# A change to a kernel

A Trainium2 kernel in raw Bass. Each change is traced through the code before it is run; then its result is given, and at the end why.

## The inputs

From the reference program:

~~~python
kernel_name = 'mk_xattn_ffn_d1_seqx_r4_c2f571'
~~~

The reference program's inputs, by name, type and shape:

~~~text
x: float32 [8, 512, 512]
ctx_2048: float32 [8, 64, 512]
itok_Sx4_0_63: int32 [512, 4]
L0_xattn_desc_router: float32 [64, 512]
L0_xattn_W_q: float32 [512, 512]
L0_xattn_b_q: float32 [512]
L0_ffn_Wg: float32 [8, 512]
L0_ffn_W1: float32 [1792, 512]
L0_ffn_W2: float32 [512, 1792]
L0_ffn_W3: float32 [1792, 512]
L0_ffn_A1: float32 [8, 32, 512]
L0_ffn_B1: float32 [8, 1792, 32]
L0_ffn_A2: float32 [8, 32, 1792]
L0_ffn_B2: float32 [8, 512, 32]
L0_ffn_A3: float32 [8, 32, 512]
L0_ffn_B3: float32 [8, 1792, 32]
~~~

## The kernel

This version passes the check below. Parts that the changes do not touch are left out, as marked.

~~~python
import concourse.bass as bass
from concourse import mybir
from contextlib import ExitStack
P = 128
B, S, H, F = 8, 512, 512, 1792
N, TOK = 64, 4
E, R = 8, 32
ER = E * R
KC = H // P
TT = S // P
FC = F // P
PAIRS = FC // 2
# ... lines 13 to 18 left out
PURE = 2 * (FIRST_FINE - MIXED)
FINE = 2 * (B - FIRST_FINE)
HALF = E // 2
# ... lines 22 to 25 left out
SLOT_WIN = ((0, 1, 0, 0, 2, 2, 10, 11), (2, 3, 10, 12, 10, 12, 12, 13))
# ... lines 27 to 31 left out
C_HOT, C_PAIR = 0, 2 * E
C_RW, C_RS, C_NB, C_ID = 2 * E + 4, 2 * E + 6, 2 * E + 7, 2 * E + 8
TABLE = 32
UPB, DNB, LORA = 2 * KC * P, H, 2 * 2 * P
RING = 5
# ... lines 37 to 122 left out
EX = E + 1
WS = N + EX
GROUPS = ((0, 4), (4, 6), (6, 7), (7, 8))
POOLED = 2
GROUP_IN = {hi: g for g, (lo, hi) in enumerate(GROUPS[:-1])}
PAD = 8
def group_of(g):
    lo, hi = GROUPS[g]
# ... lines 131 to 133 left out
def squares_b_at(b):
    return 2 * TT * (b + 2) - 2 if b < B - 2 else TT * (B + b + 1)
# ... lines 136 to 152 left out
def build(nc, io, out):
    def dram(name, shape, dt=f32):
        return nc.dram_tensor(name, shape, dt, kind="Internal").ap()
# ... lines 156 to 160 left out
    hot_scr, rw_scr = dram("hot_scr", (B, C_RW, S), bf16), dram("rw_scr", (B, 2, S))
    with ExitStack() as ctx:
# ... lines 163 to 166 left out
        def sem(name):
            return ctx.enter_context(nc.semaphore(name))
        def bank(name):
            return ctx.enter_context(nc.psum_tensor(name, [P, 512], f32))
        ident = sb("ident", [P, P])
        A_sel = sb("A_sel", [P, 2, 2, KC, 2, P], f32r)
        B2_sel = sb("B2_sel", [P, 2, 2, H], f32r)
        upb, upl = [sb("upb0", [P, 2, 2, H], f32r)], [sb("upl0", [P, 2, 2, 2, P], f32r)]
        acc, tab = [sb("acc0", [P, TT, H])], pair("tab", [P, TT, TABLE])
        xn, xs = pair("xn", [P, H]), sb("xs", [P, KC, S])
        sel_t, hot_t = sb("sel_t", [TABLE, S]), sb("hot_t", [TABLE, S], bf16)
        spread = sb("spread", [2 * E, 4, P], bf16)
# ... lines 179 to 185 left out
        with ExitStack() as early:
            def fr(name, shape, dt=f32):
                return sb(name, shape, dt, early)
            desc_nat, wg_nat, bq_nat = fr("desc_nat", [N, H]), fr("wg_nat", [E, H]), fr("bq_nat", [KC, P])
            wq_nat, bq_col, bq_wide = fr("wq_nat", [P, KC, H]), fr("bq_col", [P, KC]), fr("bq_wide", [P, KC, P])
            desc_t = fr("desc_t", [P, KC, N])
            ctx_t = fr("ctx_t", [P, KC, B * N])
            w_score, cw = fr("w_score", [P, KC, P]), fr("cw", [N, B * EX])
            ctx_in = fr("ctx_in", [N, B, H])
            tok_i, tok_f = fr("tok_i", [P, TT, TOK], i32), fr("tok_f", [P, TT, TOK])
            member, hit = fr("member", [P, TT, N]), fr("hit", [P, TT, N])
            penalty = fr("penalty", [P, TT, N])
            row = [fr(f"row{r}", [P, TT, H]) for r in range(RING)]
# ... lines 199 to 205 stand in the diff
            v_a, ln_a, nt_a = fr("v_a", [P, B, TT]), fr("ln_a", [P, B, TT]), fr("nt_a", [P, B, TT])
            v_b, ln_b, nt_b = fr("v_b", [P, B, TT]), fr("ln_b", [P, B, TT]), fr("nt_b", [P, B, TT])
            rs_a = fr("rs_a", [P, B, TT])
# ... lines 209 to 211 left out
            gp_b, eg_b = fr("gp_b", [P, B, TT]), fr("eg_b", [P, B, TT])
            den, w_two = fr("den", [P, TT, 1]), fr("w_two", [P, TT, 2])
            xg, lg = fr("xg", [P, B, TT, EX]), fr("lg", [P, TT, EX])
# ... lines 215 to 239 left out
            iota_set, iota_exp, iota_cls = fr("iota_set", [P, N]), fr("iota_exp", [P, E]), fr("iota_cls", [P, NCLASS])
# ... lines 241 to 263 left out
        xt_hi, xt_lo = sb("xt_hi", [P, KC, S], f32r), sb("xt_lo", [P, KC, S], f32r)
        am_hi, am_lo = sb("am_hi", [P, 2, 2, 2, S], f32r), sb("am_lo", [P, 2, 2, 2, S], f32r)
        mask = pair("mask", [P, 2, 2, S], bf16)
        rw = sb("rw", [P, 2, S])
        gate0, gate1 = pair("gate0_", [P, S]), pair("gate1_", [P, S])
        p_hi, p_lo = pair("p_hi", [P, S], f32r), pair("p_lo", [P, S], f32r)
        q_hi, q_lo = pair("q_hi", [P, S], f32r), pair("q_lo", [P, S], f32r)
        s_hi, s_lo = pair("s_hi", [P, S], f32r), pair("s_lo", [P, S], f32r)
        s_raw = sb("s_raw", [P, S])
        acc.append(sb("acc1", [P, TT, H]))
        g_acc = sb("g_acc", [P, 2, 2, S])
        def a_nat(m, a):
            return row[3][:, m * 2 + a, :]
        def up_from(c):
            return row[0][:, :, :].rearrange("p i c -> p (i c)")[:, 0:UPB + LORA] if c == 1 else up_nat
        def dn_from(c):
            return row[1][:, :, :].rearrange("p i c -> p (i c)")[:, 0:DNB + ER] if c == 1 else dn_nat
        def b2_nat(k):
            return row[4][:, :, :].rearrange("p i c -> p (i c)")[:, k * ER:(k + 1) * ER]
        xA, xA2, xB, xB2 = bank("xA"), bank("xA2"), bank("xB"), bank("xB2")
# ... lines 284 to 290 stand in the diff
        turn_bank = (dp[0], dp[1], dp[2], dp[0])
        consts, desc_in, wq_in, tok_in = sem("consts"), sem("desc_in"), sem("wq_in"), sem("tok_in")
        a_in, b2_in, wg_in, ctx_in_s = sem("a_in"), sem("b2_in"), sem("wg_in"), sem("ctx_loaded")
        x_in = [sem(f"x_in{r}") for r in range(RING)]
        desc_ready, desc_done = sem("desc_ready"), sem("desc_done")
        sw_ready, sw_done, sum_ready, sum_done = sem("sw_ready"), sem("sw_done"), sem("sum_ready"), sem("sum_done")
        ctx_ready, ctx_done, cw_ready, cw_done = sem("ctx_ready"), sem("ctx_done"), sem("cw_ready"), sem("cw_done")
        order, order_z = sem("order"), sem("order_z")
        sq, ln_done = sem("sq"), sem("ln_done")
# ... lines 300 to 306 stand in the diff
        m2_done, rank_ready, pos_done, scat = sem("m2_done"), sem("rank_ready"), sem("pos_done"), sem("scat")
        cnt_ready, idx_done = sem("cnt_ready"), sem("idx_done")
        small_t, small_hi, small_lo = sem("small_t"), sem("small_hi"), sem("small_lo")
# ... lines 310 to 323 left out
        x1_out, cls_zero = sem("x1_out"), sem("cls_zero")
# ... lines 325 to 339 left out
        xr = io["x"].rearrange("b (i p) h -> b p i h", p=P)
        out_rows = out.rearrange("b s h -> (b s) h")
        @block.sync
        def _(sp):
            def load_x(b):
                r = b % RING
                if b >= RING:
                    sp.wait_ge(x1_out, 16 * (b - RING + 1))
# ... lines 348 to 353 stand in the diff
                    sp.dma_start(up_nat[:, col:col + H], io[name][rows, :]).then_inc(up_one_in if c == 1 else up_nat_in, 16)
                for name, col in (("B1", 2 * H), ("B3", 2 * H + ER)):
                    sp.dma_start(up_nat[:, col:col + ER].rearrange("p (e r) -> p e r", e=E),
                                 io[name][:, rows, :].rearrange("e f r -> f e r")).then_inc(up_one_in if c == 1 else up_nat_in, 16)
            def load_dn_nat(c):
                rows, dn_nat = slice(c * P, (c + 1) * P), dn_from(c)
                sp.dma_start(dn_nat[:, 0:H].rearrange("p (k f) -> p k f", k=KC),
                             io["W2"][:, rows].rearrange("(k p) f -> p k f", p=P)).then_inc(dn_one_in if c == 1 else dn_nat_in, 16)
                sp.dma_start(dn_nat[:, H:H + ER].rearrange("p (a f) -> p a f", a=2),
                             io["A2"].rearrange("e r f -> (e r) f")[:, rows].rearrange("(a p) f -> p a f", p=P))\
# ... lines 364 to 366 left out
            def store_up(c):
# ... lines 368 to 372 left out
                for to, at in ((slice(0, P), slice(0, P)), (slice(P, WRAP), slice(0, WRAP - P))):
# ... lines 374 to 415 left out
            def load_up_lora(b, c):
                j = c % 2
                sp.wait_ge(x3b, b * FC + c - 1)
                for u, s in HALVES:
                    to = flat(up_tile(j, u, s)).rearrange("p s m f -> p (s m f)")
                    if fine(b):
                        src = up_windows[c, bass.ds(window_of(b, u, s), 2), :, :].rearrange("o r x -> (o r) x")
# ... lines 423 to 430 left out
            def load_dn(b, g):
                sp.wait_ge(dp_ready, dp_o(b, g - 1, 0 if ending(b, g) else TT) if g else DP_AT[b])
                for j in range(2):
# ... lines 434 to 436 left out
                    for u, s in HALVES:
                        to = flat(dn_tile(j, u, s)).rearrange("p s c -> p (s c)")
                        if fine(b):
                            src = dnw_scr[2 * g + j, window_of(b, u, s), :, :, :].rearrange("p s r -> p (s r)")
                            sp.dma_start(to[:, 0:P], src).then_inc(dn_in[j], 16)
                        else:
                            sp.dma_start(to, dnl_scr[2 * g + j, tile_of(b, u, s), :, :]).then_inc(dn_in[j], 16)
            def load_selected(b):
# ... lines 445 to 451 left out
                if fine(b):
                    sp.wait_ge(dp_ready, DP_AT[b])
                    for u, s in HALVES:
                        to = flat(B2_sel[:, u, :, :]).rearrange("p s c -> p (s c)")[s * P // 2:(s + 1) * P // 2, :]
                        src = b2_windows[bass.ds(window_of(b, u, s), 2), :, :].rearrange("o r x -> (o r) x")
                        sp.dma_start(to, src).then_inc(bs_in, 16)
            sp.dma_start(wq_nat[:, :, :], io["W_q"].rearrange("(k p) d -> p k d", p=P)).then_inc(wq_in, 16)
            for b in range(RING):
                load_x(b)
                if b == 0:
                    sp.dma_start(ctx_in[:, :, :], io["ctx"].rearrange("b n h -> n b h")).then_inc(ctx_in_s, 16)
# ... lines 463 to 468 left out
            for b in range(B):
                sp.wait_ge(x1_done, TT * (b + 1))
                sp.dma_start(x1_scr[b * S:(b + 1) * S, :].rearrange("(i p) h -> p i h", p=P), row[b % RING][:, :, :])\
# ... lines 472 to 485 stand in the diff
            sp.wait_ge(wt_ready, W_AT[0, 2] + 1)
            load_up_nat(2)
            sp.wait_ge(wt_ready, W_AT[0, 4] + 1)
            load_dn_nat(2)
            sp.wait_ge(small_lo, 6)
# ... lines 491 to 524 left out
        def _(pool):
# ... lines 526 to 535 left out
            def step(ins):
                steps[0] += 1
                ins.then_inc(class_step, 1)
# ... lines 539 to 609 left out
            def gather_rows(b):
                if b:
                    pool.wait_ge(ids_done, b + 1)
                else:
                    pool.wait_ge(x1_out, 16 * B)
# ... lines 615 to 627 left out
            def load_masks(b):
# ... lines 629 to 631 left out
                for s in range(2):
                    for x in range(2):
                        if fine(b):
                            src = hot_scr[b, C_PAIR + 2 * s:C_PAIR + 2 * s + 2, :]
                            pool.dma_start(mask[b % 2][x * P // 2:(x + 1) * P // 2, s, 0, :],
                                           src.unsqueeze(1).to_broadcast([2, R, S])).then_inc(mask_in, 16)
                        else:
                            src = hot_scr[b, s * E + x * HALF:s * E + (x + 1) * HALF, :]
                            pool.dma_start(mask[b % 2][:, s, x, :],
                                           src.unsqueeze(1).to_broadcast([HALF, R, S])).then_inc(mask_in, 16)
# ... lines 642 to 662 left out
            pool.memset(ident[:, :], 0.0).then_inc(consts, 1)
# ... lines 664 to 667 left out
            pool.memset(w_score[:, :, :], 0.0).then_inc(consts, 1)
            pool.memset(tri[:, :], 1.0).then_inc(consts, 1)
            pool.wait_ge(consts, 5)
            pool.memset(w_score[:, :, WS - 1:WS], 1.0 / H).then_inc(consts, 1)
# ... lines 672 to 734 left out
        def _(pe):
            def product(dst, operands, start):
# ... lines 737 to 743 left out
                for y, (lhs, rhs) in enumerate(passes):
                    mm = pe.matmul(dst, lhs, rhs, start=start and y == 0, stop=y == len(passes) - 1,
                                   skip_group_check=True)
                return mm
            def rows_front(b):
                pe.wait_ge(x_in[b % RING], 64 * (b // RING + 1))
                for i in range(TT):
                    if b == 1:
                        pe.wait_ge(ctx_done, i + 1)
                    elif b >= 2:
                        pe.wait_ge(x1_done, TT * (b - 2) + (i + 1))
                    for k in range(KC):
                        mm = pe.transpose(pt[i][:, k * P:(k + 1) * P], row[b % RING][:, i, k * P:(k + 1) * P],
# ... lines 757 to 776 stand in the diff
                if b:
                    pe.wait_ge(wdt_done, b)
                for i in range(TT):
                    mm = pe.transpose(p_wd[0:N, i * P:(i + 1) * P], wd[:, i, :], ident[:, :])
                mm.then_inc(wdt_ready, 1)
            def mixture(b):
                pe.wait_ge(wdt_done, b + 1)
                if b < B - 1:
                    pe.wait_ge(rows_done, TT * (b + 1) + TT)
# ... lines 786 to 788 left out
            def turn_context():
                pe.wait_ge(ctx_in_s, 16)
                pe.wait_ge(rows_done, TT)
                for k in range(KC):
                    for b in range(B):
                        mm = pe.transpose(pt[k][:, b * N:(b + 1) * N], ctx_in[:, b, k * P:(k + 1) * P],
                                          ident[0:N, 0:N])
                    mm.then_inc(ctx_ready, 1)
            def context_products():
                for b in range(B):
                    for k in range(KC):
                        mm = pe.matmul(p_misc[0:N, b * EX:(b + 1) * EX], ctx_t[:, k, b * N:(b + 1) * N],
                                       w_score[:, k, N:WS], start=(k == 0), stop=(k == KC - 1))
                mm.then_inc(cw_ready, 1)
            def mixture_logits(b):
# ... lines 804 to 806 left out
                groups = sum(1 for t in GROUP_IN if t < b)
                if groups:
                    pe.wait_ge(rank_read, groups)
# ... lines 810 to 813 left out
            def ranks(g):
                first, n = group_of(g)
                pe.wait_ge(m2_done, g + 1)
# ... lines 817 to 823 stand in the diff
                pe.matmul(dst, tri[:, :], c3[g][:, PAD:PAD + n, :], start=True, stop=False)
                pe.matmul(dst, ones[:, :], m2[:, first:first + n, :], start=False, stop=True).then_inc(rank_ready, 1)
            pe.wait_ge(consts, 3)
            pe.wait_ge(desc_in, 32)
            for k in range(KC):
                pe.transpose(p_misc[:, k * N:(k + 1) * N], desc_nat[:, k * P:(k + 1) * P], ident[0:N, 0:N])
            pe.transpose(p_misc[:, KC * N:KC * N + KC], bq_nat[:, :], ident[0:KC, 0:KC])
            pe.wait_ge(wg_in, 16)
            for k in range(KC):
                mm = pe.transpose(p_misc[:, 384 + k * E:384 + (k + 1) * E], wg_nat[:, k * P:(k + 1) * P],
                                  ident[0:E, 0:E])
# ... lines 835 to 837 left out
            for d in range(KC):
                for k in range(KC):
                    pe.matmul(p_sc[:, d * N:(d + 1) * N], wq_nat[:, k, d * P:(d + 1) * P], desc_t[:, k, :],
                              start=(k == 0), stop=(k == KC - 1))
            for k in range(KC):
                mm = pe.matmul(p_tok[:, 0:N], bq_wide[:, k, :], desc_t[:, k, :], start=(k == 0), stop=(k == KC - 1))
# ... lines 844 to 846 left out
            for k in range(KC):
                mm = pe.matmul(p_wd[:, 0:N + E], ones[:, :], w_score[:, k, 0:N + E], start=(k == 0),
                               stop=(k == KC - 1))
            mm.then_inc(sum_ready, 1)
            pe.wait_ge(sum_done, 1)
# ... lines 852 to 863 stand in the diff
                mixture(b)
                if b == 0:
# ... lines 866 to 888 stand in the diff
                if u == 2:
                    cols = [2 * H + m * ER + t * P for t in range(2) for m in range(2)]
                else:
                    at = H if u in (1, 4) else 0
                    cols = [at + q * P for q in range(W_WIDTH[u] // P)]
                src = up_from(c) if u < 3 else dn_from(c)
                for n, q in enumerate(cols):
                    mm = pe.transpose(dst[:, n * P:(n + 1) * P], src[:, q:q + P], ident[:, :])
                mm.then_inc(wt_ready, 1)
            for n, (c, u) in enumerate(W_ORDER[:W_FIRST]):
                if c == 1:
                    pe.wait_ge(up_one_in if u < 3 else dn_one_in, 64 if u < 3 else 32)
# ... lines 901 to 910 stand in the diff
                if u == 4 and 6 <= c <= 9:
                    pe.wait_ge(xst_done, TT + c - 5)
                elif u == 4 and c in (2, 10):
# ... lines 914 to 922 left out
                piece(made_in(c, u), u, w_bank(u))
            def turn_rows(b, i, dst):
                pe.wait_ge(xr_done, TT * b + (i + 1))
                for k in range(KC):
                    mm = pe.transpose(dst[:, k * P:(k + 1) * P], xn[i % 2][:, k * P:(k + 1) * P], ident[:, :])
                mm.then_inc(xst_ready, 1)
            def turn_table(b):
                if b:
                    pe.wait_ge(tab_in, 16 * TT * b)
                for i in range(TT):
                    if b == 0:
                        pe.wait_ge(tab_first[i], 16)
                    mm = pe.transpose(fb[0:TABLE, i * P:(i + 1) * P], tab[b % 2][:, i, :], ident[:, :])
# ... lines 936 to 939 left out
            def lora(b, j, m, s, dst):
                if b < MIXED:
                    return product(dst[:, :], [(upl[j][:, t, 0, m, :], upl[j][:, t, 1, m, :], am_hi[:, m, s, t, :],
# ... lines 943 to 957 left out
            def a_tile(b, t):
                dst = dp_tile(dp_a(b, t))
# ... lines 960 to 983 left out
            def down_g(b, g):
                k = dp_pair(b, g)
                for s, t in parts(b):
                    hi, lo = (q_hi, q_lo) if s else (p_hi, p_lo)
                    dst = dp_tile(k)
# ... lines 989 to 1002 left out
            def down_o(b, g, i):
                dst = dp_tile(dp_o(b, g, i))
# ... lines 1005 to 1010 left out
            def finish_o(b, i):
                c = slice(i * P, (i + 1) * P)
                dst = dp[dp_bank(dp_o(b, PAIRS - 1, i))]
# ... lines 1014 to 1039 left out
            def x1_base(b, c):
# ... lines 1041 to 1047 left out
                product(xA[:, :], base(j, 0), True).then_inc(x1base, 1)
            def chunk(b, c):
# ... lines 1050 to 1058 left out
                product(xB[:, :], base(j, 1), True).then_inc(x3base, 1)
# ... lines 1060 to 1075 left out
                lora(b, j, 0, 0, xA).then_inc(x1a, 1)
                lora(b, j, 0, 1, xA2).then_inc(x1b, 1)
# ... lines 1078 to 1080 left out
                lora(b, j, 1, 0, xB).then_inc(x3a, 1)
                lora(b, j, 1, 1, xB2).then_inc(x3b, 1)
# ... lines 1083 to 1085 left out
                    down_os(b, PAIRS - 2)
                weights_at(b, c, 3)
                weights_at(b, c, 4)
            turn_table(0)
# ... lines 1090 to 1095 stand in the diff
            for i in range(TT):
                if i == 3:
                    pe.wait_ge(xt_ready, 1)
                turn_rows(0, i, turn_bank[i])
# ... lines 1100 to 1122 left out
        def _(act):
            squared, logs = [0], [0]
            def squares(src, out):
                n = squared[0]
                if n >= 4:
                    act.wait_ge(sq, n - 3)
                act.activation(junk[n % 4][:, :], src, ACT.Square, accum_out=out).then_inc(sq, 1)
                squared[0] += 1
            def squares_a(b, some):
                act.wait_ge(x_in[b % RING], 64 * (b // RING + 1))
                for i in some:
                    squares(row[b % RING][:, i, :], ssq_a[:, b, i:i + 1])
            def squares_b(b):
                for i in range(TT):
                    act.wait_ge(x1_done, TT * b + (i + 1))
                    squares(row[b % RING][:, i, :], ssq_b[:, b, i:i + 1])
            def inverse_root(b, v, ln, rs, ready, done):
                act.wait_ge(ready, b + 1)
                act.activation(ln[:, b, :], v[:, b, :], ACT.Ln).then_inc(ln_done, 1)
                logs[0] += 1
                act.wait_ge(ln_done, logs[0])
# ... lines 1144 to 1159 stand in the diff
            def take_weights(b):
                act.wait_ge(wdt_ready, b + 1)
                if b:
                    act.wait_ge(cwg_ready, b)
                act.activation(wd_t[:, :], p_wd[0:N, :], ACT.Copy).then_inc(wdt_done, 1)
            act.dma_start(desc_nat[:, :], io["desc"]).then_inc(desc_in, 16)
            act.dma_start(bq_nat[:, :], io["b_q"].rearrange("(k p) -> k p", p=P)).then_inc(desc_in, 16)
            act.dma_start(wg_nat[:, :], io["Wg"]).then_inc(wg_in, 16)
            act.dma_start(tok_i[:, :, :], io["tok"].rearrange("(i p) k -> p i k", p=P)).then_inc(tok_in, 16)
# ... lines 1169 to 1175 stand in the diff
            squares_a(1, (0, 1))
            inverse_root(0, v_a, ln_a, rs_a[:, 0, :], ve_a, rs_a_s)
# ... lines 1178 to 1184 stand in the diff
                    inverse_root(b + 1, v_a, ln_a, rs_a[:, b + 1, :], ve_a, rs_a_s)
                if b + 2 < B:
                    squares_a(b + 2, (0, 1))
                if b:
                    expo(b - 1, gp_b, eg_b, gap_b, eg_b_s, 1.0)
# ... lines 1190 to 1193 left out
                if b + 2 < B:
                    take_rows(b + 2, (2, 3))
                if b < B - 1:
# ... lines 1197 to 1212 stand in the diff
                if c >= 2:
                    act.wait_ge(up_out[j] if u < 3 else dn_out[j], 16 * (UP_STORES if u < 3 else DN_STORES) * (c // 2))
                if u < 2:
                    dst, s = upb[j][:, u, 0, :], src[:, 0:H]
                elif u == 2:
                    dst = upl[j][:, :, 0, :, :]
                    s = src[:, :].rearrange("p (t m c) -> p t m c", t=2, m=2)
                elif u == 3:
                    dst, s = dnb[j][:, 0, :], src[:, 0:DNB]
                else:
                    dst, s = dnl[j][:, :, 0, :], src[:, 0:ER].rearrange("p (t c) -> p t c", t=2)
                act.activation(dst, s, ACT.Copy).then_inc(whi, 1)
            def weights_at(b, c, u):
                if b == 0 and stands(c, u):
                    piece_hi(w_piece(c, u), c + 1 if u < 3 else c, u, w_bank(u))
# ... lines 1228 to 1241 left out
            def take_turned(b, i, src):
# ... lines 1243 to 1245 left out
                act.activation(xs[:, :, i * P:(i + 1) * P], src[:, :].rearrange("p (k t) -> p k t", k=KC), ACT.Copy)\
                   .then_inc(xst_done, 1)
            def take_table(b):
# ... lines 1249 to 1254 left out
                act.activation(hot_t[:, :], fb[0:TABLE, :], ACT.Copy).then_inc(selt_done, 1)
                act.activation(sel_t[:, :], fb[0:TABLE, :], ACT.Copy).then_inc(selt_done, 1)
            def xt_split(b):
                for k in range(KC):
                    act.activation(xt_hi[:, k, :], xs[:, k, :], ACT.Copy).then_inc(xt_hi_done, 1)
            def masked_hi(b):
                units = masked_units(b)
                if fine(b):
                    for t, m, s, x in units:
                        rows = stack(m)[0]
                        act.wait_ge(dp_free, dp_a(b, t) + 1)
                        act.activation(am_hi[rows, m, s, 0, :], xn[t][rows, :], ACT.Copy).then_inc(amh, 1)
                    for t, m, s, x in units:
                        rows, again = stack(m)
                        act.activation(am_hi[again, m, s, 0, :], xn[t][rows, :], ACT.Copy).then_inc(am_two, 1)
                    return
                for n, (t, m, s, x) in enumerate(units):
                    act.wait_ge(am_raw, UNIT_AT[b] + n + 1)
                    act.activation(am_hi[:, m, s, x, :], xn[n % 2][:, :], ACT.Copy).then_inc(amh, 1)
            def highs(b, c):
# ... lines 1275 to 1279 left out
                act.activation(p_hi[j][:, :], gate0[j][:, :], ACT.Copy).then_inc(ph, 1)
                act.wait_ge(q_done, n + 1)
                act.activation(q_hi[j][:, :], gate1[j][:, :], ACT.Copy).then_inc(qh, 1)
# ... lines 1283 to 1287 left out
                act.activation(s_words(b, c)[0], s_raw[:, :], ACT.Copy).then_inc(sh, 1)
# ... lines 1289 to 1300 left out
            def chunk(b, c):
# ... lines 1302 to 1305 left out
                act.activation(xA2[:, :], xA[:, :], ACT.Copy).then_inc(seed1, 1)
# ... lines 1307 to 1310 left out
                act.activation(xB2[:, :], xB[:, :], ACT.Copy).then_inc(seed3, 1)
# ... lines 1312 to 1320 left out
                act.activation(gate0[j][:, :], xA[:, :], ACT.Silu).then_inc(silu0, 1)
                act.wait_ge(x1b, n + 1)
                act.activation(gate1[j][:, :], xA2[:, :], ACT.Silu).then_inc(silu1, 1)
                weights_at(b, c, 2)
                prepare_next(b + 1, c)
                if c != FC - 2 or not late(b):
                    highs(b, c)
                if not soon(b, c):
# ... lines 1329 to 1335 stand in the diff
            for i in range(TT):
                act.wait_ge(xst_ready, i + 1)
                act.activation(xt_hi[:, :, i * P:(i + 1) * P], turn_bank[i][:, :].rearrange("p (k t) -> p k t", k=KC),
                               ACT.Copy).then_inc(xst_done, 1)
# ... lines 1340 to 1342 left out
            for b in range(B):
# ... lines 1344 to 1347 left out
                for x in range(1 if fine(b) else 2):
                    act.wait_ge(g_done, gs_at(b) + (x + 1))
                    act.activation(p_hi[x][:, :], g_acc[:, 0, x, :], ACT.Copy).then_inc(gh, 1)
        @block.vector
        def _(v):
            count = [0]
            def link(ins):
                count[0] += 1
                ins.then_inc(order, 1)
                v.wait_ge(order, count[0])
            def wide(ap, shape):
                return ap.to_broadcast(shape)
            def allowed_sets():
# ... lines 1361 to 1363 left out
                sets = wide(iota_set[:, :].unsqueeze(1), [P, TT, N])
                for k in range(TOK):
                    one = wide(tok_f[:, :, k:k + 1], [P, TT, N])
# ... lines 1367 to 1369 left out
                link(v.tensor_scalar(penalty[:, :, :], member[:, :, :], 1.0, FAR, ALU.subtract, ALU.mult))
            def variance(b, mean, ssq, vv, nt, at, ve):
                link(v.scalar_tensor_tensor(nt[:, b, :], mean, -1.0, mean, ALU.mult, ALU.mult))
                v.wait_ge(sq, at)
                link(v.scalar_tensor_tensor(vv[:, b, :], ssq[:, b, :], 1.0 / H, nt[:, b, :], ALU.mult, ALU.add))
                v.tensor_scalar(vv[:, b, :], vv[:, b, :], EPS, None, ALU.add).then_inc(ve, 1)
            def newton(b, vv, nt, rs, done):
                v.wait_ge(done, b + 1)
# ... lines 1378 to 1392 stand in the diff
                if b:
                    means_b(b - 1)
                for i in range(TT):
                    ins = v.max(top_a[:, i, :], sc[:, i, :])
                link(ins)
                v.tensor_tensor(gp_a[:, b, :], top_a[:, :, 1], top_a[:, :, 0], ALU.subtract).then_inc(gap_a, 1)
                for i in range(TT):
                    ins = v.max_index(ix_a[:, i, :], top_a[:, i, :], sc[:, i, :])
                link(ins)
                link(v.tensor_copy(ixf_a[:, :, :], ix_a[:, :, 0:2]))
            def mixture_weights(b):
                sets = wide(iota_set[:, :].unsqueeze(1), [P, TT, N])
                for s in range(2):
                    v.tensor_tensor(oh[:, s, :, :], sets, wide(ixf_a[:, :, s:s + 1], [P, TT, N]), ALU.is_equal)
# ... lines 1407 to 1411 left out
                for s in range(2):
                    ins = v.tensor_tensor(oh[:, s, :, :], oh[:, s, :, :], wide(w_two[:, :, s:s + 1], [P, TT, N]),
                                          ALU.mult)
                link(ins)
# ... lines 1416 to 1418 left out
            def residual(b):
                x = row[b % RING]
                for i in range(TT):
                    v.wait_ge(mix_ready, TT * b + (i + 1))
                    v.tensor_tensor(x[:, i, :], pt[i][:, :], x[:, i, :], ALU.add).then_inc(x1_done, 1)
            def means_b(b):
                v.wait_ge(cwg_ready, b + 1)
                link(v.tensor_tensor(lg[:, :, :], p_misc[:, 0:TT * EX].rearrange("p (i e) -> p i e", i=TT),
                                     xg[:, b, :, :], ALU.add))
                v.sem_inc(cwg_done, 1)
                variance(b, lg[:, :, E], ssq_b, v_b, nt_b, squares_b_at(b), ve_b)
            def best_experts(b):
                k = b * TT
                rs = tbl[:, k:k + TT, C_RS]
                for i in range(TT):
                    ins = v.max(top_b[:, i, :], lg[:, i, 0:E])
                link(ins)
                for i in range(TT):
                    ins = v.max_index(ix_b[:, i, :], top_b[:, i, :], lg[:, i, 0:E])
# ... lines 1438 to 1441 left out
                v.tensor_tensor(gp_b[:, b, :], gp_b[:, b, :], rs, ALU.mult).then_inc(gap_b, 1)
                link(v.scalar_tensor_tensor(tbl[:, k:k + TT, C_NB], lg[:, :, E], -1.0, rs, ALU.mult, ALU.mult))
            def classes(g):
                k, n = group_of(g)
                every = slice(k, k + n)
                if g == POOLED:
                    v.wait_ge(m2_done, POOLED)
# ... lines 1449 to 1488 left out
            def slot_weights(g):
# ... lines 1490 to 1493 left out
                v.wait_ge(eg_b_s, (k + n) // TT)
# ... lines 1495 to 1503 left out
            def positions(g):
# ... lines 1505 to 1509 left out
                v.sem_inc(rank_read, 1)
# ... lines 1511 to 1532 left out
            def plan():
# ... lines 1534 to 1552 left out
                for w, (lo, hi) in enumerate(((0, 2), (2, 6), (6, 8))):
                    ins = v.tensor_scalar(pure8[:, lo:hi], before8[:, lo:hi], end3[:, w:w + 1], -1.0, ALU.subtract, ALU.mult)
# ... lines 1555 to 1560 left out
            def plan_pure():
# ... lines 1562 to 1565 left out
                for s in range(2):
                    ins = v.tensor_scalar(tsel[:, s, :], sub_no[:, 0:PURE], sum3[:, 2 - s:3 - s], None, ALU.is_ge)
                ins.then_inc(idx_done, 1)
            def plan_fine():
# ... lines 1570 to 1573 left out
                for s in range(2):
# ... lines 1575 to 1579 left out
                    ins = v.tensor_scalar(window[:, s, :], moved[:, 0:FINE], float(SLOT_WIN[s][0]), None, ALU.add)
                ins.then_inc(idx_done, 1)
            v.wait_ge(desc_ready, 1)
            v.tensor_copy(desc_t[:, :, :], p_misc[:, 0:KC * N].rearrange("p (k n) -> p k n", k=KC))
            link(v.tensor_copy(bq_col[:, :], p_misc[:, KC * N:KC * N + KC]))
            v.wait_ge(consts, 6)
            v.tensor_copy(w_score[:, :, N:N + E], p_misc[:, 384:384 + KC * E].rearrange("p (k n) -> p k n", k=KC))
            for k in range(KC):
                ins = v.tensor_scalar(bq_wide[:, k, :], ones[:, :], bq_col[:, k:k + 1], None, ALU.mult)
            ins.then_inc(desc_done, 1)
            allowed_sets()
            v.wait_ge(sw_ready, 1)
            v.tensor_copy(w_score[:, :, 0:N], p_sc[:, 0:KC * N].rearrange("p (k n) -> p k n", k=KC))\
             .then_inc(sw_done, 1)
            v.tensor_tensor(penalty[:, :, :], wide(p_tok[:, 0:N].unsqueeze(1), [P, TT, N]), penalty[:, :, :], ALU.add)\
             .then_inc(bias_used, 1)
            v.wait_ge(sum_ready, 1)
            v.scalar_tensor_tensor(w_score[:, :, 0:N + E], wide(p_wd[:, 0:N + E].unsqueeze(1), [P, KC, N + E]), -1.0 / H,
                                   w_score[:, :, 0:N + E], ALU.mult, ALU.add).then_inc(sum_done, 1)
            v.wait_ge(consts, 16 + len(c3 + pf + pf_p))
            means_a(0)
            for b in range(B):
# ... lines 1602 to 1605 left out
                if b - 1 in GROUP_IN:
                    if GROUP_IN[b - 1] < POOLED:
                        slot_weights(GROUP_IN[b - 1])
                    positions(GROUP_IN[b - 1])
                if b:
# ... lines 1611 to 1618 stand in the diff
            means_b(B - 1)
            positions(2)
            best_experts(B - 1)
            classes(3)
# ... lines 1623 to 1625 left out
            def small_lo_part(u):
                v.wait_ge(small_hi, u + 1)
                if u < 4:
                    at = (slice(None), u // 2, u % 2)
# ... lines 1630 to 1636 stand in the diff
                j = c % 2
                if u < 2:
                    t, s = upb[j][:, u, :, :], src[:, 0:H]
                    h, lo = t[:, 0, :], t[:, 1, :]
                elif u == 2:
                    h, lo = upl[j][:, :, 0, :, :], upl[j][:, :, 1, :, :]
                    s = src[:, :].rearrange("p (t m c) -> p t m c", t=2, m=2)
                elif u == 3:
                    h, lo, s = dnb[j][:, 0, :], dnb[j][:, 1, :], src[:, 0:DNB]
                else:
                    h, lo = dnl[j][:, :, 0, :], dnl[j][:, :, 1, :]
                    s = src[:, 0:ER].rearrange("p (t c) -> p t c", t=2)
                v.tensor_tensor(lo, s, h.bitcast(f32), ALU.subtract).then_inc(wlo, 1)
            def weights_at(b, c, u):
                if b == 0 and stands(c, u):
                    piece_lo(w_piece(c, u), c + 1 if u < 3 else c, u, w_bank(u))
# ... lines 1653 to 1661 left out
            def masked_fine(b):
# ... lines 1663 to 1666 left out
                for n, (t, m, s, x) in enumerate(masked_units(b)):
# ... lines 1668 to 1671 left out
            def masked(b):
# ... lines 1673 to 1684 left out
                for n, (t, m, s, x) in enumerate(units):
                    src = dp[dp_bank(dp_a(b, t))]
# ... lines 1687 to 1711 left out
            def g_adds(b, g):
                for x in range(len(parts(b))):
                    k = dp_pair(b, g) + x
                    v.wait_ge(dp_ready, k + 1)
                    if g:
                        ins = v.tensor_tensor(g_cell(b, x), dp[dp_bank(k)][:, :], g_cell(b, x), ALU.add)
                    else:
                        ins = v.tensor_copy(g_cell(b, x), dp[dp_bank(k)][:, :])
                    ins.then_inc(dp_free, 1)
# ... lines 1721 to 1725 left out
            def lows(b, c):
# ... lines 1727 to 1734 left out
                hi, lo = s_words(b, c)
                v.tensor_tensor(lo, s_raw[:, :], hi.bitcast(f32), ALU.subtract).then_inc(sl, 1)
            def chunk(b, c):
# ... lines 1738 to 1761 left out
                v.tensor_tensor(gate0[j][:, :], xB[:, :], gate0[j][:, :], ALU.mult).then_inc(p_done, 1)
# ... lines 1763 to 1766 left out
                v.tensor_tensor(gate1[j][:, :], xB2[:, :], gate1[j][:, :], ALU.mult).then_inc(q_done, 1)
# ... lines 1768 to 1784 left out
                weights_at(b, c, 4)
                if c == 2 and b < B - 1:
                    take_ids(b + 1)
# ... lines 1788 to 1797 stand in the diff
            for i in range(TT):
                v.wait_ge(xst_done, i + 1)
                at = (slice(None), slice(None), slice(i * P, (i + 1) * P))
# ... lines 1801 to 1806 left out
            for b in range(B):
# ... lines 1808 to 1815 left out
                if fine(b):
                    for s in range(2):
                        for x in range(2):
                            src, to = slice(x * P // 2, (x + 1) * P // 2), slice(s * P // 2, (s + 1) * P // 2)
                            v.tensor_tensor(g_acc[to, int(x != s), 1, :], g_acc[src, s, 0, :], mask[b % 2][src, s, 0, :],
# ... lines 1821 to 1843 left out
def kernel(**inputs):
# ... lines 1845 to 1849 left out
    arrays, io = {}, {}
    for name, short in _INS.items():
        a = _np.ascontiguousarray(inputs[name])
        arrays[f"in_{name}"] = a
        io[short] = nc.dram_tensor(f"in_{name}", a.shape, _mybir.dt.from_np(a.dtype), kind="ExternalInput").ap()
# ... lines 1855 to 1858 left out
~~~

## The check

Each version is built for the chip and then run in the instruction-level simulator with its race detector on. The run must end, and the outputs must be finite and agree with the reference within bounds. A version can fail by a data race, a semaphore race, a deadlock, NaN or inf, wrong values, a read of memory that it has not written, or a refusal by the build. The simulator fills memory that was never written with NaN and refuses most reads of bytes that still belong to an earlier tile.

## Change 1, to the kernel above

~~~diff
--- before.py
+++ after.py
@@ -199,7 +199,7 @@
             tbl = fr("tbl", [P, B * TT, TABLE])
             zeros = fr("zeros", [P, NCLASS * AREA // P * TABLE // 8])
             junk = [fr(f"junk{r}", [P, H]) for r in range(4)]
-            xs_f, sc_t = fr("xs_f", [P, KC, S]), fr("sc_t", [P, S])
+            xs_f = fr("xs_f", [P, KC, S])
             sc, oh = fr("sc", [P, TT, N]), fr("oh", [P, 2, TT, N])
             wd, wd_t = fr("wd", [P, TT, N]), fr("wd_t", [N, S])
             ssq_a, ssq_b = fr("ssq_a", [P, B, TT]), fr("ssq_b", [P, B, TT])
@@ -284,7 +284,8 @@
         dp = [bank(f"dp{i}") for i in range(3)]
         fb = bank("fb")
         pt, p_sc, p_tok, p_wd, p_misc = (xA, xA2, xB, xB2), dp[0], dp[1], dp[2], fb
-        small_bank = (xA, xA2, xB, xB2)
+        small_bank = (xA, xA2, xB, xB2, p_sc, p_tok)
+        score_bank = (p_sc, p_tok)
         rank_bank = (p_misc, p_misc, p_sc, p_tok)
         def w_bank(u):
             return fb if u == 4 else dp[2]
@@ -300,7 +301,7 @@
         ve_a, ve_b, rs_a_s, rs_b_s = sem("ve_a"), sem("ve_b"), sem("rs_a_done"), sem("rs_b_done")
         bias_used, rank_read = sem("bias_used"), sem("rank_read")
         rows_ready, rows_done = sem("rows_ready"), sem("rows_done")
-        sct_ready, sct_done, tok_ready, tok_done = sem("sct_ready"), sem("sct_done"), sem("tok_ready"), sem("tok_done")
+        tok_ready, tok_done = sem("tok_ready"), sem("tok_done")
         gap_a, gap_b, eg_a_s, eg_b_s = sem("gap_a"), sem("gap_b"), sem("eg_a_done"), sem("eg_b_done")
         wd_done, wdt_ready, wdt_done = sem("wd_done"), sem("wdt_ready"), sem("wdt_done")
         mix_ready, x1_done, cwg_ready, cwg_done = sem("mix_ready"), sem("x1_done"), sem("cwg_ready"), sem("cwg_done")
@@ -348,6 +349,16 @@
                     sp.wait_ge(sq, squares_b_at(b - RING))
                 for i in range(TT):
                     sp.dma_start(row[r][:, i, :], xr[b, :, i, :]).then_inc(x_in[r], 16)
+            def load_small():
+                sp.wait_ge(x1_out, 16 * RING)
+                sp.wait_ge(sq, squares_b_at(RING - 1))
+                for m, name in enumerate(("A1", "A3")):
+                    sp.dma_start(row[3][:, m * 2:(m + 1) * 2, :],
+                                 io[name].rearrange("e r h -> (e r) h").rearrange("(a p) h -> p a h", p=P))\
+                      .then_inc(a_in, 16)
+                for k in range(KC):
+                    sp.dma_start(b2_nat(k).rearrange("p (e r) -> p e r", e=E),
+                                 io["B2"][:, k * P:(k + 1) * P, :].rearrange("e p r -> p e r")).then_inc(b2_in, 16)
             def load_up_nat(c):
                 rows, up_nat = slice(c * P, (c + 1) * P), up_from(c)
                 for name, col in (("W1", 0), ("W3", H)):
@@ -472,14 +483,9 @@
                   .then_inc(x1_out, 16)
                 if b + RING < B:
                     load_x(b + RING)
+                if b == RING:
+                    load_small()
             sp.wait_ge(x1_out, 16 * B)
-            for m, name in enumerate(("A1", "A3")):
-                sp.dma_start(row[3][:, m * 2:(m + 1) * 2, :],
-                             io[name].rearrange("e r h -> (e r) h").rearrange("(a p) h -> p a h", p=P))\
-                  .then_inc(a_in, 16)
-            for k in range(KC):
-                sp.dma_start(b2_nat(k).rearrange("p (e r) -> p e r", e=E),
-                             io["B2"][:, k * P:(k + 1) * P, :].rearrange("e p r -> p e r")).then_inc(b2_in, 16)
             sp.wait_ge(sq, squares_b_at(6))
             load_up_nat(1)
             load_dn_nat(1)
@@ -757,20 +763,14 @@
                                           ident[:, :])
                     mm.then_inc(rows_ready, 1)
             def scores(b):
-                for x in range(2):
-                    pe.wait_ge(rows_done, TT * b + 2 * (x + 1))
-                    if b:
-                        pe.wait_ge(sct_done, b)
-                    c = slice(x * 2 * P, (x + 1) * 2 * P)
+                if b >= 2:
+                    pe.wait_ge(tok_done, b - 1)
+                for i in range(TT):
+                    pe.wait_ge(rows_done, TT * b + (i + 1))
+                    dst = score_bank[b % 2][:, i * P:i * P + WS]
                     for k in range(KC):
-                        mm = pe.matmul(p_sc[:, c], w_score[:, k, :], xs_f[:, k, c], start=(k == 0), stop=(k == KC - 1))
-                mm.then_inc(sct_ready, 1)
-            def scores_back(b):
-                pe.wait_ge(sct_done, b + 1)
-                if b:
-                    pe.wait_ge(tok_done, b)
-                for i in range(TT):
-                    mm = pe.transpose(p_tok[:, i * P:(i + 1) * P], sc_t[:, i * P:(i + 1) * P], ident[:, :])
+                        mm = pe.matmul(dst, xs_f[:, k, i * P:(i + 1) * P], w_score[:, k, 0:WS], start=(k == 0),
+                                       stop=(k == KC - 1))
                 mm.then_inc(tok_ready, 1)
             def weights_front(b):
                 pe.wait_ge(wd_done, b + 1)
@@ -817,7 +817,7 @@
                 if g < 2:
                     pe.wait_ge(cwg_done, GROUPS[g][1] + 1)
                 elif g == 2:
-                    pe.wait_ge(sct_done, B)
+                    pe.wait_ge(tok_done, B - 1)
                 else:
                     pe.wait_ge(tok_done, B)
                 dst = rank_bank[g][:, P:P + n * NCLASS]
@@ -852,12 +852,10 @@
             scores(0)
             turn_context()
             pe.wait_ge(bias_used, 1)
-            scores_back(0)
             for b in range(B):
                 if b < B - 1:
                     rows_front(b + 1)
                     scores(b + 1)
-                    scores_back(b + 1)
                 if b - 1 in GROUP_IN:
                     ranks(GROUP_IN[b - 1])
                 weights_front(b)
@@ -866,23 +864,22 @@
                     context_products()
                 mixture_logits(b)
             ranks(2)
+            pe.wait_ge(a_in, 32)
+            pe.wait_ge(x1_done, TT * B)
+            for u in range(4):
+                for k in range(KC):
+                    mm = pe.transpose(small_bank[u][:, k * P:(k + 1) * P], a_nat(u % 2, u // 2)[:, k * P:(k + 1) * P],
+                                      ident[:, :])
+                mm.then_inc(small_t, 1)
             ranks(3)
             pe.wait_ge(wdt_done, B)
             pe.matmul(p_wd[:, 0:NCLASS], ones[:, :], m2[:, B * TT, :], start=True, stop=True)\
               .then_inc(cnt_ready, 1)
-            pe.wait_ge(a_in, 32)
-            for u in range(4):
-                x, m = u // 2, u % 2
-                pe.wait_ge(x1_done, TT * B)
-                for k in range(KC):
-                    mm = pe.transpose(small_bank[u % 4][:, k * P:(k + 1) * P], a_nat(m, x)[:, k * P:(k + 1) * P],
-                                      ident[:, :])
-                mm.then_inc(small_t, 1)
             pe.wait_ge(b2_in, 64)
             for x in range(2):
-                pe.wait_ge(small_lo, x + 1)
+                pe.wait_ge(rank_read, 3 + x)
                 for k in range(KC):
-                    mm = pe.transpose(small_bank[x][:, k * P:(k + 1) * P], b2_nat(k)[:, x * P:(x + 1) * P],
+                    mm = pe.transpose(small_bank[4 + x][:, k * P:(k + 1) * P], b2_nat(k)[:, x * P:(x + 1) * P],
                                       ident[:, :])
                 mm.then_inc(small_t, 1)
             def piece(c, u, dst):
@@ -901,10 +898,10 @@
                 else:
                     pe.wait_ge(up_nat_in if u < 3 else dn_nat_in, 64 if u < 3 else 32)
                 if n < 4:
-                    pe.wait_ge(small_lo, 3 + n)
+                    pe.wait_ge(small_lo, 1 + n)
                 else:
                     pe.wait_ge(wlo, n - 3)
-                piece(c, u, small_bank[(2 + n) % 4])
+                piece(c, u, small_bank[n % 4])
             def weights_at(b, c, u):
                 if b or not stands(c, u):
                     return
@@ -1090,6 +1087,7 @@
             pe.wait_ge(spread_made, 3)
             pe.wait_ge(selt_done, 1)
             pe.wait_ge(wlo, W_FIRST)
+            pe.wait_ge(small_lo, 6)
             for x in range(4):
                 pe.matmul(small_bank[x][:, :], spread[:, x, :], hot_t[0:2 * E, :], start=True, stop=True)\
                   .then_inc(mask_made, 1)
@@ -1144,16 +1142,11 @@
                 act.activation(rs, ln[:, b, :], ACT.Exp, scale=-0.5).then_inc(done, 1)
             def take_rows(b, some):
                 if b:
-                    act.wait_ge(sct_ready, b)
+                    act.wait_ge(tok_ready, b)
                 for i in some:
                     act.wait_ge(rows_ready, TT * b + (i + 1))
                     act.activation(xs_f[:, :, i * P:(i + 1) * P], pt[i][:, :].rearrange("p (k t) -> p k t", k=KC),
                                    ACT.Copy).then_inc(rows_done, 1)
-            def take_scores(b):
-                act.wait_ge(sct_ready, b + 1)
-                if b:
-                    act.wait_ge(tok_ready, b)
-                act.activation(sc_t[:, :], p_sc[:, :], ACT.Copy).then_inc(sct_done, 1)
             def expo(b, gp, eg, ready, done, scale):
                 act.wait_ge(ready, b + 1)
                 act.activation(eg[:, b, :], gp[:, b, :], ACT.Exp, scale=scale).then_inc(done, 1)
@@ -1169,7 +1162,6 @@
             act.preload_act_table_set("natural_log_exp_and_others")
             squares_a(0, range(TT))
             take_rows(0, range(TT))
-            take_scores(0)
             for k in range(KC):
                 act.wait_ge(ctx_ready, k + 1)
                 act.activation(ctx_t[:, k, :], pt[k][:, :], ACT.Copy).then_inc(ctx_done, 1)
@@ -1178,7 +1170,6 @@
             take_rows(1, range(TT))
             expo(0, gp_a, eg_a, gap_a, eg_a_s, SCALE)
             squares_a(1, (2, 3))
-            take_scores(1)
             for b in range(B):
                 take_weights(b)
                 if b < B - 1:
@@ -1197,16 +1188,15 @@
                     expo(b + 1, gp_a, eg_a, gap_a, eg_a_s, SCALE)
                 if b + 2 < B:
                     squares_a(b + 2, (2, 3))
-                    take_scores(b + 2)
-            expo(B - 1, gp_b, eg_b, gap_b, eg_b_s, 1.0)
             for u in range(4):
                 x, m = u // 2, u % 2
                 act.wait_ge(small_t, u + 1)
                 act.activation(A_sel[:, x, m, :, 0, :], small_bank[u][:, :].rearrange("p (k c) -> p k c", k=KC),
                                ACT.Copy).then_inc(small_hi, 1)
+            expo(B - 1, gp_b, eg_b, gap_b, eg_b_s, 1.0)
             for x in range(2):
                 act.wait_ge(small_t, 5 + x)
-                act.activation(B2_sel[:, x, 0, :], small_bank[x][:, :], ACT.Copy).then_inc(small_hi, 1)
+                act.activation(B2_sel[:, x, 0, :], small_bank[4 + x][:, :], ACT.Copy).then_inc(small_hi, 1)
             def piece_hi(n, c, u, src):
                 act.wait_ge(wt_ready, n + 1)
                 j = c % 2
@@ -1329,7 +1319,7 @@
                     weights_at(b, c, 3)
                 weights_at(b, c, 4)
             for n, (c, u) in enumerate(W_ORDER[:W_FIRST]):
-                piece_hi(n, c, u, small_bank[(2 + n) % 4])
+                piece_hi(n, c, u, small_bank[n % 4])
             take_table(0)
             normal_row(0, 0)
             normal_row(0, 1)
@@ -1378,15 +1368,16 @@
                 link(v.scalar_tensor_tensor(nt[:, b, :], rs, -0.5, rs, ALU.mult, ALU.mult))
                 link(v.tensor_tensor(nt[:, b, :], nt[:, b, :], vv[:, b, :], ALU.mult))
                 link(v.scalar_tensor_tensor(rs, nt[:, b, :], 1.5, rs, ALU.add, ALU.mult))
-            seen = p_tok[:, :].rearrange("p (i n) -> p i n", i=TT)
+            def seen(b):
+                return score_bank[b % 2][:, :].rearrange("p (i n) -> p i n", i=TT)
             def means_a(b):
                 v.wait_ge(tok_ready, b + 1)
-                link(v.tensor_copy(xg[:, b, :, :], seen[:, :, N:WS]))
+                link(v.tensor_copy(xg[:, b, :, :], seen(b)[:, :, N:WS]))
                 variance(b, xg[:, b, :, E], ssq_a, v_a, nt_a, squares_a_at(b), ve_a)
             def best_sets(b):
                 newton(b, v_a, nt_a, rs_a[:, b, :], rs_a_s)
                 for i in range(TT):
-                    ins = v.scalar_tensor_tensor(sc[:, i, :], seen[:, i, 0:N], rs_a[:, b, i:i + 1], penalty[:, i, :],
+                    ins = v.scalar_tensor_tensor(sc[:, i, :], seen(b)[:, i, 0:N], rs_a[:, b, i:i + 1], penalty[:, i, :],
                                                  ALU.mult, ALU.add)
                 link(ins)
                 v.sem_inc(tok_done, 1)
@@ -1611,8 +1602,9 @@
                     best_experts(b - 1)
                 if GROUP_IN.get(b, 0) >= POOLED:
                     classes(GROUP_IN[b])
+                residual(b)
+                if GROUP_IN.get(b, 0) >= POOLED:
                     slot_weights(GROUP_IN[b])
-                residual(b)
                 if b == 0:
                     v.wait_ge(cw_ready, 1)
                     v.tensor_copy(cw[:, :], p_misc[0:N, 0:B * EX]).then_inc(cw_done, 1)
@@ -1630,7 +1622,7 @@
                     h, lo = A_sel[at + (slice(None), 0)], A_sel[at + (slice(None), 1)]
                     src = small_bank[u][:, :].rearrange("p (k c) -> p k c", k=KC)
                 else:
-                    h, lo, src = B2_sel[:, u - 4, 0, :], B2_sel[:, u - 4, 1, :], small_bank[u - 4][:, :]
+                    h, lo, src = B2_sel[:, u - 4, 0, :], B2_sel[:, u - 4, 1, :], small_bank[u][:, :]
                 v.tensor_tensor(lo, src, h.bitcast(f32), ALU.subtract).then_inc(small_lo, 1)
             def piece_lo(n, c, u, src):
                 v.wait_ge(whi, n + 1)
@@ -1788,10 +1780,10 @@
             for u in range(6):
                 small_lo_part(u)
             for n, (c, u) in enumerate(W_ORDER[:W_FIRST // 2]):
-                piece_lo(n, c, u, small_bank[(2 + n) % 4])
+                piece_lo(n, c, u, small_bank[n % 4])
             for n, (c, u) in enumerate(W_ORDER[:W_FIRST]):
                 if c == 1:
-                    piece_lo(n, c, u, small_bank[(2 + n) % 4])
+                    piece_lo(n, c, u, small_bank[n % 4])
             for x in range(4):
                 v.wait_ge(mask_made, x + 1)
                 v.tensor_copy(mask[0][:, x // 2, x % 2, :], small_bank[x][:, :]).then_inc(mask_taken, 1)
~~~

### Trace

1. Hunks in order.
 - `sc_t` is dropped from SBUF.
 - `small_bank` grows to six entries (adding dp[0] and dp[1]), and `score_bank = (p_sc, p_tok)` appears.
 - Semaphores `sct_ready` and `sct_done` go.
 - `load_small()` is added on the sync queue (`x1_out`, `sq`, `a_in`, `b2_in`, row[3], row[4]). It is called at b == RING, and the old loads after `x1_out >= 16 * B` go.
 - `scores` writes token-major products straight to a score bank; `scores_back` goes.
 - `ranks(2)` waits on `tok_done`.
 - The A transposes move between `ranks(2)` and `ranks(3)`; the B2 transposes go to dp[0] and dp[1].
 - Weight pieces use `small_bank[n % 4]`; a `small_lo` 6 wait is added.
 - ACT loses `take_scores`, and its last `expo` moves.
 - `seen` becomes a function of b.
 - `residual` moves before `slot_weights`.
 - `small_lo_part` and `piece_lo` change banks.

2. Is the new score product legal? `pe.matmul(dst, xs_f[:, k, i * P:(i + 1) * P], w_score[:, k, 0:WS], ...)` has K = 128, M = 128 and N = WS = 64 + 9 = 73. The output is columns 128i to 128i+72 of a 512-column fp32 bank; for i = 3 it ends at 456. The four groups run one after another, and each closes before the next start. The Trainium skill (PSUM page) says a start clears bits and not data, so finished groups keep their sums. `seen(b)` reads columns 0:N and N:WS of each 128 block, all written. This closes.

3. Is a score bank overwritten while still read? scores(0) writes p_sc after `sum_done`, an increment that comes after the vector engine's p_sc copy. scores(1) writes p_tok; its earlier bias columns were read under `bias_used`, and `pe.wait_ge(bias_used, 1)` stands before the loop. scores(2) waits `tok_done` >= 1, raised by best_sets(0) after `link(ins)`. scores(7) waits for 6, raised by best_sets(5), the previous user of p_tok. Closed by `if b >= 2: pe.wait_ge(tok_done, b - 1)`.

4. Is `xs_f` safe without `sct_ready`? `take_rows(b)` waits `tok_ready` >= b, raised by the last matmul of scores(b-1). The reader waits `rows_done` tile by tile. It holds for b = 1, 4 and 7.

5. Rank banks: ranks(2) writes p_sc after `tok_done` >= 7, which means best_sets(6), the last even item. ranks(3) writes p_tok after 8, which means best_sets(7). Both close. The B2 transposes wait `rank_read` 3 and 4, raised in `positions` for p_sc and p_tok respectively.

6. Does the reordering deadlock? PE runs ranks(2), then waits `a_in` and `x1_done` 32. residual(7) now precedes slot_weights(2) and needs only mixture(7), issued before ranks(2). ACT needs `small_t` 4 before its last `expo`; that count needs no `eg_b_s` value of 8. ranks(3) needs classes(3), which precedes the printed point where `eg_b_s` 8 is needed. No cycle appears in printed lines.

7. Banks xA to xB2: the A transposes wait `x1_done` 32, so residual(7) has read pt. Pieces n = 0..3 wait `small_lo` 1 + n, matching the A parts. Later pieces wait `wlo` n - 3. dp[0] and dp[1] are reused by `turn_bank` after the new `small_lo` 6 wait. Closed.

8. Now `load_small`. It writes row[3] (A1, A3) and row[4] (B2). Row 3 holds x of b = 3 and row 4 holds b = 4; x of 5, 6 and 7 goes to rows 0, 1 and 2, so no later load returns to 3 or 4. ACT reads are covered by `sq >= squares_b_at(4)` = 2·4·6 - 2 = 46, if the count means what its use in `variance` implies.

9. The other reader of rows 3 and 4 is the x1 store: `sp.dma_start(x1_scr[...], row[b % RING][:, :, :])` with `.then_inc(x1_out, 16)`. Is that store finished when the load starts? The sync queue goes:
 - b = 0: store, load_x(5) waits 16.
 - b = 1: store, load_x(6) waits 32.
 - b = 2: store, load_x(7) waits 48.
 - b = 3: wait `x1_done` 16, store.
 - b = 4: wait `x1_done` 20, store.
 - b = 5: wait `x1_done` 24, store, then `load_small`.
 
 At `load_small`, six stores have been issued, whose increments total 96. Its wait is `sp.wait_ge(x1_out, 16 * RING)`, that is 80.

10. Can 80 be reached without stores 3 and 4 both complete? After b = 2 the semaphore stands at 48 for certain. Stores 3, 4 and 5 may then be in flight together, adding to one semaphore. Stores 3 and 5 complete gives 80 with store 4 unfinished; a mixture of partial per-engine increments does as well. The Trainium skill's DMA page says two DMAs in flight sharing one semaphore can satisfy such a wait early, and that completion is not first-in first-out per issuing engine. The `x1_done` wait before store 5 concerns vector results, not the landing of store 4. The `sq` wait concerns ACT reads.

11. Does another wait close it? Between the stores at b = 3, 4 and 5 the loop has only `sp.wait_ge(x1_done, ...)`, as `load_x` is skipped once b + RING reaches 8. The earlier uses of `x1_out` wait for exactly the total issued at that point: 16, 32, 48 and 16·B = 128. The old loads stood behind the 128 wait. Here 80 of 96 is a partial count, met by different sets of increments. The B2 loads into row[4] may overlap store 4's reads, and the A loads may likewise overtake store 3.

12. Remaining: `residual` before `slot_weights` touches only pt and row in printed lines. The bodies of `classes` and `slot_weights` are partly left out, so shared scratch there cannot be judged.

13. Weighing: the score, rank and small-bank rewiring is ordered by printed waits. The fault is the wait of 80 on `x1_out` with three stores outstanding on it. The ambiguous wait is structural on the sync queue, present whatever the actual timing; the overlap on row[3] and row[4] is its consequence and depends on the schedule. The forecast is that the race detector reports the semaphore wait, with a data race on the rows as the next likeliest outcome.

Verdict before the run: it fails with a semaphore race (chance of passing: 12 in 100).

### Result

The version failed with a semaphore race.

~~~text
SemaphoreRace: SP (I-120) waits for semaphore $196 x1_out >= 80, which can be met by SP (I-114) (incremented it to 64), SP (I-116) (incremented it to 80) and also by SP (I-116) (incremented it to 80), SP (I-118) (incremented it to 96): on hardware the wait may pass after either.
~~~

## Trying a fix

Steps 9 to 11 found it: SP (I-114), (I-116) and (I-118) are stores 3, 4 and 5, raising x1_out to 64, 80 and 96. SP (I-120) in load_small must await all 96 issued, 16 * (RING + 1).

~~~diff
--- before.py
+++ after.py
@@ -351,5 +351,5 @@
                     sp.dma_start(row[r][:, i, :], xr[b, :, i, :]).then_inc(x_in[r], 16)
             def load_small():
-                sp.wait_ge(x1_out, 16 * RING)
+                sp.wait_ge(x1_out, 16 * (RING + 1))
                 sp.wait_ge(sq, squares_b_at(RING - 1))
                 for m, name in enumerate(("A1", "A3")):
~~~

At load_small six stores are issued, so 96 needs every one complete; stores 6 and 7 follow the wait on the same queue. Rows 3 and 4 are then free of their stores. No deadlock appears, since store 5 waits for nothing after its issue. The remaining risk is a second fault in the bank or scratch rewiring that this race hid; the printed waits speak against one. Chance of passing: 83 in 100.

The patched version passed the check.

The run confirms that waiting for 96 clears the semaphore race and that no second fault of the simulated check was behind it; the patched version was not run on a chip. The patch cures the fault with more order than needed: `load_small` loses its overlap with store 5, which reads row 0. "Must await all 96" is too strong, as a separate semaphore for stores 3 and 4, with the later waits for `16 * B` adjusted to it, would also serve (not run).

## Why change 1 failed

Where a wait counts increments by DMAs, an increment that it does not count is safe only when it is ordered after the wait or after the counted increments; store 5's was neither. The Trainium skill's DMA page gives the ground: completion is not first-in first-out. Before the change, the wait for `16 * B` protected these loads. On a chip, a load's write could pass a store's read only where the two run on different engines or rings (not run).

The trace in hindsight. Steps 9 to 11 decided it. The sums recount correctly, and so do 46 for `squares_b_at(4)` and 73 for `WS`.

One sentence is too narrow: step 9 calls the x1 store the other reader of rows 3 and 4, but `rows_front` on PE and `residual` on the vector engine read them too. The `x1_done` wait before each store covers `residual`, which itself comes after PE's transposes of that row, so the verdict does not change.

Step 11's overlap of loads with stores 3 and 4 needs a qualification: within one ring a later packet's write comes after an earlier packet's read, so it can arise only across rings or engines.

Step 6 leans on left-out lines for where `slot_weights(3)` is called, and step 5 for `positions(3)`. Step 12 says openly that scratch in `classes` and `slot_weights` is not visible. Step 8 takes the meaning of the `sq` count from its use in `variance`. The patched version keeps all of this, so the check found no fault there; that settles nothing about a chip.

To carry over. Where a wait rests on a semaphore that several DMAs increment, compare it with the total of all increments that may have been issued by that point: a smaller number says which DMAs have landed only where the increments it leaves out are ordered after those it counts.
